# A change to a kernel

A Trainium2 kernel in Tile for eight cores. Each change is traced through the code before it is run; then its result is given, and at the end why.

## The inputs

From the reference program:

~~~python
kernel_name = 'mk_adj_ffn_d1_adj_r2_437445'
~~~

The reference program's inputs, by name, type and shape, before any split over the cores:

~~~text
x: bfloat16 [2048, 512]
adj: bfloat16 [2048, 2048]
L0_gnn_W_seq: bfloat16 [512, 512]
L0_gnn_a1: bfloat16 [32]
L0_gnn_a2: bfloat16 [32]
L0_gnn_W_out: bfloat16 [512, 512]
L0_gnn_b_out: bfloat16 [512]
L0_ffn_gate: bfloat16 [8, 512]
L0_ffn_corr_bias: bfloat16 [8]
L0_ffn_w1: bfloat16 [8, 256, 256]
L0_ffn_w2: bfloat16 [8, 256, 256]
L0_ffn_fc1_w: bfloat16 [256, 512]
L0_ffn_fc2_w: bfloat16 [512, 256]
L0_ffn_up_w: bfloat16 [2048, 512]
L0_ffn_down_w: bfloat16 [512, 2048]
~~~

## The kernel

This version passes the check below. Parts that the changes do not touch are left out, as marked.

~~~python
import contextlib
import numpy as np
import ml_dtypes
import concourse.tile as tile
import concourse.bass as bass
from concourse import mybir
from concourse.libnrt import logical_to_physical_core_id, get_dma_mask_from_physical, PhysicalAddress
A = mybir.AluOpType
ACT = mybir.ActivationFunctionType
AX = mybir.AxisListType
bf = mybir.dt.bfloat16
hf = mybir.dt.float16
f32 = mybir.dt.float32
G = [list(range(8))]
ALL = ("core_a", "core_b", "hbm")
NA = 7
NV = 16 - NA
NP = 4
IT = [(0, 96), (96, 96), (192, 64)]
SLIM = 7.5
WLIM = 2.4
def input_shard_spec():
    return {
        "x": (ALL, None),
        "adj": (ALL, None),
        "L0_ffn_up_w": (ALL, None),
        "L0_ffn_down_w": (None, ALL),
        "L0_ffn_w1": (ALL, None, None),
        "L0_ffn_w2": (ALL, None, None),
        "L0_ffn_fc1_w": (ALL, None),
        "L0_ffn_fc2_w": (ALL, None),
    }
def _consts(nc):
# ... lines 34 to 54 left out
    idx[:] = np.tile(-np.arange(8) * 2.4e-7, 2)[None]
# ... lines 56 to 63 left out
def exact_attention(tc, ins, xall, ident, Em, hid, acc, accl, zp):
    nc = tc.nc
    V, S, T = nc.vector, nc.scalar, nc.tensor
    pid = V.partition_id()
    with tc.sbuf_pool(name="ex1", bufs=1) as e1:
        adjn = e1.tile([128, 2048], bf, name="exadj")
        Wb = adjn[:].rearrange("p (k d) -> p k d", k=4)
        nc.sync.dma_start(out=Wb, in_=ins["L0_gnn_W_seq"].rearrange("(k p) d -> p k d", p=128))
        W = e1.tile([128, 4, 512], f32, name="exW")
        V.tensor_copy(out=W[:], in_=Wb)
        ab = e1.tile([128, 2, 32], bf, name="exab")
        for q, nm in enumerate(("L0_gnn_a1", "L0_gnn_a2")):
            nc.sync.dma_start(out=ab[:, q, :], in_=ins[nm].rearrange("(o d) -> o d", o=1).broadcast_to([128, 32]))
        af = e1.tile([128, 2, 32], f32, name="exaf")
        V.tensor_copy(out=af[:], in_=ab[:])
        idf = e1.tile([128, 128], f32, name="exid")
        V.tensor_copy(out=idf[:], in_=ident)
        Eh = e1.tile([16, 128], f32, name="exE")
        eps = e1.tile([128, 1], f32, name="exeps")
        V.memset(eps[:], 1e-5)
        seq = e1.tile([128, 16, 512], f32, name="exseq")
        s2T = e1.tile([16, 2048], f32, name="exs2T")
        sc = e1.tile([128, 2048], f32, name="exsc")
        one = e1.tile([128, 512], f32, name="exone")
        xn = e1.tile([128, 512], f32, name="exxn")
        xnT = e1.tile([128, 4, 128], f32, name="exxnT")
        st = e1.tile([128, 6], f32, name="exst")
        mv = e1.tile([128, 2], f32, name="exmv")
        rs = e1.tile([128, 1], f32, name="exrs")
        sn = e1.tile([128, 2, 16], f32, name="exsn")
        s1 = e1.tile([128, 256], f32, name="exs1")
        den = e1.tile([128, 1], f32, name="exden")
        sh = e1.tile([128, 16, 32], f32, name="exsh")
        src = e1.tile([128, 512], bf, name="exsrc")
        y = e1.tile([128, 512], f32, name="exy")
        pT = e1.tile([128, 4, 128], f32, name="expT")
        sj = e1.tile([16, 512], f32, name="exsj")
        o = e1.tile([128, 32], f32, name="exo")
        shv = sh[:].rearrange("p a b -> p (a b)")
        ps = zp.tile([128, 1024], f32, name="z")[:, 0:512].rearrange("p (a b) -> p a b", a=4)
        po = zp.tile([128, 1024], f32, name="z")[:, 0:512]
# ... lines 105 to 128 left out
        with tc.For_i(0, 32, 1) as ih:
            it = ih // 16
            h = ih % 16
            nc.sync.dma_start(out=adjn[:, None, :], in_=adjv[:, bass.ds(it, 1), :])
            V.tensor_scalar(out=adjn[:], in0=adjn[:], scalar1=-1.0, scalar2=None, op0=A.add)
            V.tensor_copy(out=Eh[:], in_=Em[0:16, bass.ds(h * 128, 128)])
            V.tensor_copy(out=den[:], in_=s1[:, bass.ds(pid * 32 + ih, 1)])
            V.tensor_copy(out=sh[:], in_=seq[:, :, bass.ds(h * 32, 32)])
            with tc.For_i(0, 4, 1) as c:
                V.tensor_copy(out=sj[:], in_=s2T[:, bass.ds(c * 512, 512)])
                T.matmul(po, lhsT=Eh[:], rhs=sj[:], start=True, stop=True)
                V.tensor_scalar(out=y[:], in0=po, scalar1=den[:, 0:1], scalar2=None, op0=A.add)
                V.scalar_tensor_tensor(out=sc[:, bass.ds(c * 512, 512)], in0=y[:], scalar=0.2, in1=y[:], op0=A.mult, op1=A.max)
            V.scalar_tensor_tensor(out=sc[:], in0=adjn[:], scalar=65500.0, in1=sc[:], op0=A.mult, op1=A.add)
            V.tensor_reduce(out=rs[:], in_=sc[:], axis=AX.X, op=A.max)
            V.tensor_scalar(out=rs[:], in0=rs[:], scalar1=-1.0, scalar2=None, op0=A.mult)
            S.activation(out=sc[:], in_=sc[:], func=ACT.Exp, bias=rs[:, 0:1], scale=1.0)
            V.tensor_reduce(out=rs[:], in_=sc[:], axis=AX.X, op=A.add)
            V.reciprocal(out=rs[:], in_=rs[:])
            V.memset(o[:], 0.0)
            with tc.For_i(0, 16, 1) as k:
                V.tensor_copy(out=y[:, 0:128], in_=sc[:, bass.ds(k * 128, 128)])
                V.tensor_copy(out=y[:, 128:160], in_=shv[:, bass.ds(k * 32, 32)])
                T.transpose(ps[:, 0, :], y[:, 0:128], idf[:])
                V.tensor_copy(out=pT[:, 0, :], in_=ps[:, 0, :])
                T.matmul(po[:, 0:32], lhsT=pT[:, 0, :], rhs=y[:, 128:160], start=True, stop=True)
                V.tensor_tensor(out=o[:], in0=o[:], in1=po[:, 0:32], op=A.add)
            V.tensor_scalar(out=hidv[:, bass.ds(ih * 32, 32)], in0=o[:], scalar1=rs[:, 0:1], scalar2=None, op0=A.mult)
        for it in range(2):
# ... lines 158 to 162 left out
def kernel(tc, ins, outs):
    nc = tc.nc
    V, S, P, T, Y = nc.vector, nc.scalar, nc.gpsimd, nc.tensor, nc.sync
    c_a, c_r, c_b, c_f0, c_f1, c_i = _consts(nc)
    c_f = [c_f0, c_f0, c_f1]
    with tc.sbuf_pool(name="w", bufs=1) as w:
        att_scope, pre_scope = contextlib.ExitStack(), contextlib.ExitStack()
        attp = att_scope.enter_context(tc.sbuf_pool(name="att", bufs=1))
        prep = pre_scope.enter_context(tc.sbuf_pool(name="presb", bufs=1))
        def wt(shape, dt, name):
            return w.tile(shape, dt, name=name)
        def wa(shape, dt, name):
            return attp.tile(shape, dt, name=name)
        def wp(shape, dt, name):
            return prep.tile(shape, dt, name=name)
# ... lines 178 to 184 left out
        negidx = wt([128, 16], f32, "negidx")
        ones = wt([128, 128], bf, "ones")
        epsc = wt([128, 1], f32, "epsc")
        identh = wt([128, 128], hf, "identh")
# ... lines 189 to 191 left out
        hid = wt([128, 2, 512], hf, "hid")
        bad = wt([128, 4], f32, "bad")
        mw = wt([128, 2], f32, "mw")
        badh = wt([128, 1], bf, "badh")
        flag = wt([1, 1], mybir.dt.int32, "flag")
        Wseq = wp([128, 4, 512], bf, "Wseq")
        Rep = wp([32, 128], bf, "Rep")
        av = wp([32, 2], bf, "av")
        wn_up = wp([128, 2, 512], bf, "wn_up")
        wn_dn = wp([128, 4, 256], bf, "wn_dn")
        wn_1 = wp([128, 2, 256], bf, "wn_1")
        wn_2 = wp([128, 2, 256], bf, "wn_2")
        wn_f1 = wp([32, 512], bf, "wn_f1")
        wn_f2 = wp([64, 256], bf, "wn_f2")
        gate = wp([8, 512], bf, "gate")
        xT0 = wp([128, 4, 256], bf, "xT0")
        WT = wp([128, 4, 512], bf, "WT")
        cs = wp([128, 512], f32, "cs")
        adjn = wp([128, 2, 2048], bf, "adjn")
        rT = wp([128, 256], hf, "rT")
        rn = wp([128, 3, 16], hf, "rn")
        seq = [wp([128, 512], f32, f"seq{t}") for t in range(2)]
        At = [wa([n + 32, 2048], bf, f"At{k}") for k, (_, n) in enumerate(IT)]
        D = [wa([n + 32, NA * n], hf, f"D{k}") for k, (_, n) in enumerate(IT)]
        adjT = wa([128, 16, 256], bf, "adjT")
        VSl = [wa([128, 528], hf, f"VSl{t}") for t in range(2)]
        SVl = wa([128, 2, 2 * NV + 2], hf, "SVl")
# ... lines 219 to 223 left out
        Tn = wa([32, 256], bf, "Tn")
        Bl = wa([128, 3328], bf, "Bl")
        R = wa([128, NV, 256], hf, "R")
        ident = ca[:, 0:128]
        maskA = ca[:, 128:256].rearrange("p (k c) -> p k c", k=4)
        E = Em[:].rearrange("p (h c) -> p h c", h=16)
        manual = contextlib.ExitStack()
        manual.enter_context(tc.manual_schedule())
        psum_scope = contextlib.ExitStack()
        adp = psum_scope.enter_context(tc.psum_pool(name="adp", bufs=3, reuse_waits="tile"))
        with tc.psum_pool(name="pre", bufs=5, reuse_waits="tile") as pre:
            dps = adp.tile([128, 512], f32, name="dps", tag="atp")
            def pt(shape, dt, name):
                return pre.tile(shape, dt, name=name, tag="pre")
            def idle(n, cols=512):
                for _ in range(n):
                    T.matmul(dps[:, 0:cols], lhsT=warm[:, 0:128], rhs=warm[:, 0:cols], start=True, stop=True)
            V.memset(warm[:], 0.0)
            V.memset(Em[:], 0.0)
            V.memset(rT[:], 0.0)
            S.dma_start(out=ca[:], in_=c_a[:, :])
            Y.dma_start(out=xt[:], in_=ins["x"].rearrange("(t p) d -> p t d", p=128))
            wsv = ins["L0_gnn_W_seq"].rearrange("(k p) d -> p k d", p=128)
            S.dma_start(out=Wseq[:, 0:2], in_=wsv[:, 0:2])
            Y.dma_start(out=Wseq[:, 2:4], in_=wsv[:, 2:4])
            Y.dma_start(out=av[:, 1:2], in_=ins["L0_gnn_a2"].rearrange("(p o) -> p o", o=1))
            S.preload_act_table_set("natural_log_exp_and_others")
            P.memset(epsc[:], 1e-5)
            P.dma_start(out=Rep[:], in_=c_r[:, :])
            P.dma_start(out=av[:, 0:1], in_=ins["L0_gnn_a1"].rearrange("(p o) -> p o", o=1))
            P.memset(ones[:], 1.0)
            for it in range(2):
                Y.dma_start(out=adjn[:, it, :], in_=ins["adj"][it * 128:it * 128 + 128, :])
            for k, (i0, n) in enumerate(IT):
                Y.dma_start(out=At[k][0:n, :], in_=ins["adj"][i0:i0 + n, :])
            Y.dma_start(out=Em[0:16, :], in_=c_b[:, :])
            for k, (i0, n) in enumerate(IT):
                Y.dma_start(out=D[k][n:n + 32, :], in_=c_f[k][:, :])
            Y.dma_start(out=wn_up[:], in_=ins["L0_ffn_up_w"].rearrange("(t p) d -> p t d", p=128))
            Y.dma_start(out=wn_dn[:], in_=ins["L0_ffn_down_w"].rearrange("(t p) f -> p t f", p=128))
            Y.dma_start(out=wn_1[:], in_=ins["L0_ffn_w1"][0].rearrange("(t p) f -> p t f", p=128))
            Y.dma_start(out=wn_2[:], in_=ins["L0_ffn_w2"][0].rearrange("(t p) f -> p t f", p=128))
            Y.dma_start(out=wn_f1[:], in_=ins["L0_ffn_fc1_w"][:, :])
            Y.dma_start(out=wn_f2[:], in_=ins["L0_ffn_fc2_w"][:, :])
            Y.dma_start(out=gate[:], in_=ins["L0_ffn_gate"][:, :])
            Y.dma_start(out=Wout[:], in_=ins["L0_gnn_W_out"].rearrange("(k p) d -> p k d", p=128))
            Y.dma_start(out=bout[:], in_=ins["L0_gnn_b_out"].rearrange("(o d) -> o d", o=1))
            Y.dma_start(out=cbias[:], in_=ins["L0_ffn_corr_bias"].rearrange("(o d) -> o d", o=1).broadcast_to([128, 8]))
            Y.dma_start(out=negidx[:], in_=c_i[:, :])
            coll = tc.collective(
# ... lines 274 to 278 left out
            if True:
                V.tensor_copy(out=identh[:], in_=ident)
                V.memset(SVl[:, :, 2 * NV + 1:2 * NV + 2], 0.0)
                st = [wp([128, 6], f32, f"st{t}") for t in range(2)]
                mv = [wp([128, 2], f32, f"mv{t}") for t in range(2)]
                nm = [wp([128, 1], f32, f"nm{t}") for t in range(2)]
                rs = [wp([128, 1], f32, f"rs{t}") for t in range(2)]
                idle(6)
                xps = [pt([128, 4, 128], bf, f"xtp{t}") for t in range(2)]
                for t in range(2):
                    for dt in range(4):
                        T.transpose(xps[t][:, dt, :], xt[:, t, dt * 128:(dt + 1) * 128], ident)
                    S.copy(out=xT0[:, :, t * 128:(t + 1) * 128], in_=xps[t][:])
                for t in range(2):
                    V.bn_stats(out=st[t][:], in_=xt[:, t, :])
# ... lines 294 to 299 left out
                for t in range(2):
                    S.activation(out=rs[t][:], in_=rs[t][:], func=ACT.Exp, scale=-0.5)
                idle(4, 256)
                wps = [pt([128, 2, 512], bf, f"wtp{kk}") for kk in range(2)]
                for dt in range(4):
                    for kt in range(4):
                        T.transpose(wps[kt // 2][:, kt % 2, dt * 128:(dt + 1) * 128], Wseq[:, dt, kt * 128:(kt + 1) * 128], ident)
                arep = pt([128, 2], f32, "arep")
                T.matmul(arep[:], lhsT=Rep[:], rhs=av[:], start=True, stop=True)
                acol = wp([128, 2], f32, "acol")
                Ab = wp([128, 4, 32], bf, "Ab")
                S.copy(out=WT[:, 0, :], in_=wps[0][:, 0, :])
                V.tensor_copy(out=WT[:, 2, :], in_=wps[1][:, 0, :])
                S.copy(out=WT[:, 1, :], in_=wps[0][:, 1, :])
                V.tensor_copy(out=WT[:, 3, :], in_=wps[1][:, 1, :])
                V.tensor_copy(out=acol[:], in_=arep[:])
                for q in range(2):
                    V.tensor_scalar(out=Ab[:, :, q * 16:q * 16 + 16], in0=maskA[:, :, q * 16:q * 16 + 16], scalar1=acol[:, q:q + 1], scalar2=None, op0=A.mult)
                csp = pt([128, 512], f32, "csp")
                for dt in range(4):
                    T.matmul(csp[:], lhsT=ones[:], rhs=Wseq[:, dt, :], start=(dt == 0), stop=(dt == 3))
                S.copy(out=cs[:], in_=csp[:])
                sq = wp([128, 512], f32, "sq")
                cn = wp([128, 4], f32, "cn")
                def square(kt):
                    S.activation(out=sq[:], in_=WT[:, kt, :], func=ACT.Square, accum_out=cn[:, kt:kt + 1])
                square(0)
                idle(3, 256)
                wap = pt([128, 4, 32], f32, "wap")
                for dt in range(4):
                    for kt in range(4):
                        T.matmul(wap[:, dt, :], lhsT=WT[:, kt, dt * 128:(dt + 1) * 128], rhs=Ab[:, kt, :], start=(kt == 0), stop=(kt == 3))
                Wa = wp([128, 2, 4, 32], bf, "Wa")
                V.tensor_copy(out=Wa[:, 0], in_=wap[:])
                V.tensor_tensor(out=Wa[:, 1], in0=wap[:], in1=Wa[:, 0], op=A.subtract)
                sps = []
                def seq_mm(t):
                    sp = pt([128, 512], f32, f"sp{t}")
                    for dt in range(4):
                        T.matmul(sp[:], lhsT=xT0[:, dt, t * 128:(t + 1) * 128], rhs=Wseq[:, dt, :], start=(dt == 0), stop=(dt == 3))
                    sps.append(sp)
                seq_mm(0)
                cwp_ = pt([128, 32], f32, "cwp_")
                for q in range(2):
                    for dt in range(4):
                        T.matmul(cwp_[:], lhsT=ones[:], rhs=Wa[:, q, dt, :], start=(q + dt == 0), stop=(q + dt == 4))
                snp = pt([128, 2, 32], f32, "snp")
                for t in range(2):
                    for q in range(2):
                        for dt in range(4):
                            T.matmul(snp[:, t, :], lhsT=xT0[:, dt, t * 128:(t + 1) * 128], rhs=Wa[:, q, dt, :], start=(q + dt == 0), stop=(q + dt == 4))
                seq_mm(1)
                V.scalar_tensor_tensor(out=seq[0][:], in0=cs[:], scalar=nm[0][:, 0:1], in1=sps[0][:], op0=A.mult, op1=A.add)
                csa = wp([128, 32], f32, "csa")
                S.copy(out=csa[:], in_=cwp_[:])
                square(1)
                ss = [wp([128, 32], f32, f"ss{t}") for t in range(2)]
                tf = [wp([128, 16], f32, f"tf{t}") for t in range(2)]
                v2 = [wp([128, 16], f32, f"v2{t}") for t in range(2)]
# ... lines 359 to 362 left out
                for t in range(2):
                    V.scalar_tensor_tensor(out=ss[t][:], in0=csa[:], scalar=nm[t][:, 0:1], in1=snp[:, t, :], op0=A.mult, op1=A.add)
                for t in range(2):
                    V.tensor_scalar(out=ss[t][:], in0=ss[t][:], scalar1=rs[t][:, 0:1], scalar2=None, op0=A.mult)
# ... lines 367 to 380 left out
                def adj_mm(n):
                    for _ in range(n):
                        q, jj, it = adj_todo.pop(0)
                        if len(ap) <= q:
                            ap.append(adp.tile([128, 4, 256], bf, name="atp", tag="atp"))
                        j = q * 4 + jj
                        T.transpose(ap[q][:, jj, it * 128:(it + 1) * 128], adjn[:, it, j * 128:(j + 1) * 128], ident)
                def adj_copy(q, eng):
                    eng(out=adjT[:, q * 4:q * 4 + 4, :], in_=ap[q][:])
                blocks = []
                blocks += [(dt * 256 + ft * 128, wn_up[:, ft, dt * 128:(dt + 1) * 128], 128) for dt in range(4) for ft in range(2)]
                blocks += [(1024 + ft * 512 + dt * 128, wn_dn[:, dt, ft * 128:(ft + 1) * 128], 128) for ft in range(2) for dt in range(4)]
                blocks += [(2048 + lt * 256 + nt * 128, wn_1[:, nt, lt * 128:(lt + 1) * 128], 128) for lt in range(2) for nt in range(2)]
                blocks += [(2560 + nt * 256 + lt * 128, wn_2[:, lt, nt * 128:(nt + 1) * 128], 128) for nt in range(2) for lt in range(2)]
                blocks += [(3072 + dt * 32, wn_f1[:, dt * 128:(dt + 1) * 128], 32) for dt in range(4)]
                blocks += [(3200 + lt * 64, wn_f2[:, lt * 128:(lt + 1) * 128], 64) for lt in range(2)]
                blocks += [(3328 + dt * 8, gate[:, dt * 128:(dt + 1) * 128], 8) for dt in range(4)]
                def weights(i, ps):
                    c0 = i * 1024
                    while blocks and blocks[0][0] < c0 + 1024:
                        c, src, kp = blocks.pop(0)
                        T.transpose(ps[:, c - c0:c - c0 + kp], src, ident[0:kp, 0:kp])
                    return ps
                adj_mm(8)
                for t in range(2):
                    V.tensor_scalar(out=tb[t][:, 0], in0=tf[t][:], scalar1=-1.0, scalar2=None, op0=A.mult)
                tTp = pt([32, 256], bf, "tTp")
                for t in range(2):
                    V.scalar_tensor_tensor(out=tb[t][:, 1], in0=tf[t][:], scalar=-1.0, in1=tb[t][:, 0], op0=A.mult, op1=A.subtract)
                    T.transpose(tTp[:, t * 128:(t + 1) * 128], tb[t][:].rearrange("p a b -> p (a b)"), ident)
                for t in range(2):
                    V.tensor_reduce(out=SVl[:, t, 2 * NV:2 * NV + 1], in_=ss[t][:], axis=AX.X, op=A.max, apply_absolute_value=True)
                for t in range(2):
                    V.tensor_scalar(out=v2r[t][:], in0=v2[t][:], scalar1=rs[t][:, 0:1], scalar2=None, op0=A.mult)
                S.copy(out=Tn[:], in_=tTp[:])
                inc_s = cc.remote_dma_broadcast_einops(SV8[:].rearrange("p r t c -> p r (t c)"), SVl[:].rearrange("p t c -> p (t c)"),
                                                       remote_sem=cc.sems[7], repeat="R p f -> S p R f")
# ... lines 418 to 423 left out
                for t in range(2):
                    T.transpose(rTp[:, t * 128:(t + 1) * 128], rh[t][:], identh[:])
                S.copy(out=rT[0:16, :], in_=rTp[:])
                adj_copy(0, S.copy)
                adj_mm(8)
                inc = {}
                def values(t):
                    V.tensor_tensor(out=vsv[t][:, :, 0:32], in0=seq[t][:].rearrange("p (h e) -> p h e", e=32),
                                    in1=v2r[t][:, :, None].broadcast_to([128, 16, 32]), op=A.mult)
                    inc[1 + t] = cc.remote_dma_broadcast_einops(VS8[t][:], VSl[t][:], remote_sem=cc.sems[1 + t], repeat="R p f -> S p R f")
                def weighted(t):
                    P.tensor_tensor(out=TVl[t][:].rearrange("p (h e) -> p h e", e=33), in0=vsv[t][:, 0:NA, :],
                                    in1=SVs[:, t, :][:, :, None].broadcast_to([128, NA, 33]), op=A.mult)
                    inc[3 + t] = cc.remote_dma_broadcast_einops(TV8[t][:], TVl[t][:], remote_sem=cc.sems[3 + t], repeat="R p f -> S p R f")
                values(0)
                V.scalar_tensor_tensor(out=seq[1][:], in0=cs[:], scalar=nm[1][:, 0:1], in1=sps[1][:], op0=A.mult, op1=A.add)
                weighted(0)
                values(1)
# ... lines 442 to 448 left out
                def diag(k, eng):
                    i0, n = IT[k]
                    eng.tensor_tensor(out=D[k][0:n, :].rearrange("p (h i) -> p h i", h=NA),
                                      in0=identh[0:n, None, 0:n].broadcast_to([n, NA, n]),
                                      in1=rn[0:n, k, 0:NA][:, :, None].broadcast_to([n, NA, n]), op=A.mult)
                diag(0, V)
                diag(1, P)
                for hh in range(0, NV, 2):
                    m = min(2, NV - hh)
                    if hh == 8:
                        idle(1)
                    ps = pt([128, 2, 256], f32, f"Rp{hh}")
                    for q in range(m):
                        T.matmul(ps[:, q, :], lhsT=E[:, NA + hh + q, :], rhs=rT[:], start=True, stop=True)
                    S.copy(out=R[:, hh:hh + m, :], in_=ps[:, 0:m, :])
                diag(2, V)
                idle(2)
                adj_mm(8)
                cc.wait_inc(cc.sems[7], inc_s, acquire=[SV8[:]])
                cc.wait_inc(cc.sems[0], inc_t, acquire=[a[n:n + 32, :] for a, (_, n) in zip(At, IT)])
                cc.wait_inc(cc.sems[1], inc[1], acquire=[VS8[0][:]])
        with tc.psum_pool(name="z", bufs=2, reuse_waits="tile") as zp, tc.psum_pool(name="wtr", bufs=1, reuse_waits="tile") as wtr:
            pb = pre_scope.enter_context(tc.sbuf_pool(name="pb", bufs=3, reuse_waits="tile"))
            seen = set()
            def accum(it, h0, h1, lhsT, rhs):
                bank = 2 if h0 == 15 else it
                first = bank not in seen
                seen.add(bank)
                out = accl[:, it, :] if h0 == 15 else acc[it][:, h0 * 33:h1 * 33]
                T.matmul(out, lhsT=lhsT, rhs=rhs, start=first, stop=True, skip_group_check=True)
            order = [(t, r) for t in range(2) for r in range(8)]
            NS = len(order)
            lin = [(t, r, it) for t, r in order for it in range(2)]
            prev, late, small = None, None, []
            for n_ in range(NS):
                chunks = [[], [], []]
# ... lines 485 to 488 left out
                if n_ < NS:
                    t, r = order[n_]
                    jt = r * 2 + t
                    Pm = pb.tile([128, 16, 256], hf, name="Pm")
                    npool = NP if n_ < NS - 1 else 2
                    def cut(h0, h1):
                        V.tensor_tensor(out=Pm[:, h0:h1, :].rearrange("p h (i u) -> p h i u", u=2), in0=R[:, h0 - NA:h1 - NA, :].rearrange("p h (i u) -> p h i u", u=2),
                                        in1=SV8[:, r, t, 2 * (h0 - NA):2 * (h1 - NA)].rearrange("p (h u) -> p h u", u=2)[:, :, None, :].broadcast_to([128, h1 - h0, 128, 2]), op=A.max)
                    def mask(eng, h0, h1, Pm=Pm, jt=jt):
                        eng.tensor_tensor(out=Pm[:, h0:h1, :], in0=Pm[:, h0:h1, :], in1=adjT[:, jt, None, :].broadcast_to([128, h1 - h0, 256]), op=A.mult)
                    if n_ == 0:
                        cut(NA, NA + npool)
                        mask(P, NA, NA + npool)
                        cut(NA + npool, 16)
                    else:
                        cut(NA, 16)
                        mask(P, NA, NA + npool)
                    if n_ == 1:
                        adj_copy(2, V.tensor_copy)
                    if late is not None:
                        late()
                    for _ in range(2):
                        if small:
                            small.pop(0)()
                    def late(mask=mask, h0=NA + npool):
                        mask(V, h0, 16)
                if n_ == 1:
                    acc = [adp.tile([128, 495], f32, name=f"acc{k}", tag="atp") for k in range(2)]
                    acct = adp.tile([128, 72], f32, name="accl", tag="atp")
                    accl = acct[:, 0:66].rearrange("p (t e) -> p t e", t=2)
                    deg = acct[:, 66:70]
                for k, (i0, n) in enumerate(IT):
                    if n_ < NS:
                        z = zp.tile([128, 1024], f32, name="z")
                        tot = NA * n
                        if n_ == 0 and k == 0:
                            T.matmul(z[:, 0:512], lhsT=warm[:, 0:128], rhs=warm[:], start=True, stop=True)
                        for c0 in range(0, tot, 512):
                            c1 = min(tot, c0 + 512)
                            T.matmul(z[:, c0:c1], lhsT=At[k][:, jt * 128:(jt + 1) * 128], rhs=D[k][:, c0:c1], start=True, stop=True)
                        S.activation(out=Pm[:, 0:NA, i0:i0 + n], in_=z[:, 0:tot].rearrange("p (h i) -> p h i", h=NA), func=ACT.Relu)
                        if n_ == 0 and k == 0:
                            adj_mm(8)
                    if prev is not None:
                        for it, h in chunks[k]:
                            accum(it, h, h + 1, pm_[:, h, it * 128:it * 128 + 128], VS8[tp][:, rp_, h * 33:(h + 1) * 33])
                    if n_ >= 2 and k < 2:
                        for _ in range(1 + (n_ in (3, 4, 5, 6) and k == 0)):
                            if lin:
                                tl, rl, it = lin.pop(0)
                                accum(it, 0, NA, adjT[:, rl * 2 + tl, it * 128:it * 128 + 128], TV8[tl][:, rl, :])
                if n_ == 0:
                    adj_copy(3, S.copy)
                if n_ in (1, 3, 5):
                    b = n_ // 2
                    S.copy(out=Bl[:, b * 1024:b * 1024 + 1024], in_=wps_[:])
                if n_ in (0, 2, 4, 6):
                    wps_ = weights(n_ // 2, wtr.tile([128, 1024], bf, name="wtr"))
                if n_ == 7:
                    S.copy(out=Bl[:, 3072:3328], in_=wps_[:, 0:256])
                    S.copy(out=gT[:].rearrange("p k e -> p (k e)"), in_=wps_[:, 256:288])
                if n_ == 1:
                    cc.wait_inc(cc.sems[3], inc[3], acquire=[TV8[0][:]])
                if n_ == 2:
                    inc_x = cc.remote_dma_broadcast_einops(
                        xall[:].rearrange("p r t d -> p r (t d)"), xt[:].rearrange("p t d -> p (t d)"), remote_sem=cc.sems[6], repeat="R p f -> S p R f")
                    cc.wait_inc(cc.sems[2], inc[2], acquire=[VS8[1][:]])
                    cc.wait_inc(cc.sems[4], inc[4], acquire=[TV8[1][:]])
                if n_ == 8:
                    inc_b = cc.remote_dma_broadcast_einops(B8[:], Bl[:], remote_sem=cc.sems[5], repeat="R p f -> S p R f")
                if n_ in (7, 8):
                    square(n_ - 5)
                if 2 <= n_ < 10:
                    for j in range((n_ - 2) * 2, (n_ - 2) * 2 + 2):
                        for it in range(2):
                            T.matmul(deg[:, it:it + 1], lhsT=adjT[:, j, it * 128:it * 128 + 128], rhs=ones[:, 0:1], start=False, stop=True, skip_group_check=True)
                if n_ == 8:
                    sx = wt([128, 2], f32, "sx")
                    small.append(lambda: V.tensor_reduce(out=mw[:, 0:1], in_=cn[:], axis=AX.X, op=A.max))
                    small.append(lambda: V.tensor_reduce(out=sx[:, 0:1], in_=SV8[:, :, 0, 2 * NV], axis=AX.X, op=A.max))
                    small.append(lambda: V.tensor_scalar(out=bad[:, 2:3], in0=mw[:, 0:1], scalar1=WLIM, scalar2=None, op0=A.is_gt))
                    small.append(lambda: V.tensor_reduce(out=sx[:, 1:2], in_=SV8[:, :, 1, 2 * NV], axis=AX.X, op=A.max))
                    small.append(lambda: V.tensor_scalar(out=mw[:], in0=sx[:], scalar1=SLIM, scalar2=None, op0=A.is_gt))
                if n_ == 11:
                    small.append(lambda: V.tensor_scalar(out=bad[:, 0:2], in0=deg[:, 0:2], scalar1=0.5, scalar2=None, op0=A.is_lt))
                    small.append(lambda: V.tensor_tensor(out=bad[:, 3:4], in0=mw[:, 0:1], in1=mw[:, 1:2], op=A.add))
                    small.append(lambda: V.tensor_reduce(out=mw[:, 0:1], in_=bad[:], axis=AX.X, op=A.add))
                    small.append(lambda: V.tensor_copy(out=badh[:], in_=mw[:, 0:1]))
                if n_ == 13:
                    assert not small
                    T.matmul(deg[0:1, 2:3], lhsT=badh[:], rhs=ones[:, 0:1], start=False, stop=True, skip_group_check=True)
                if n_ == 14:
                    small.append(lambda: V.tensor_copy(out=flag[:], in_=deg[0:1, 2:3]))
                prev = (Pm, t, r, npool)
            late()
            rv = nc.values_load(flag[0:1, 0:1], min_val=0, max_val=1024)
            pm_, tp, rp_, np_ = prev
            for it in range(2):
                for tl, rl, i2 in [l for l in lin if l[2] == it]:
                    accum(it, 0, NA, adjT[:, rl * 2 + tl, it * 128:it * 128 + 128], TV8[tl][:, rl, :])
                if it == 0:
                    for i2 in range(2):
# ... lines 591 to 598 left out
            att_scope.close()
            with tc.If(rv > 0):
                exact_attention(tc, ins, xall, ident, Em, hid, acc, accl, zp)
            rc = [wt([128, 16], f32, f"rc{it}") for it in range(2)]
            for it in range(2):
# ... lines 604 to 608 left out
                V.tensor_tensor(out=hv[:, 0:15, :], in0=av_[:, :, 0:32], in1=rc[it][:, 0:15, None].broadcast_to([128, 15, 32]), op=A.mult)
        psum_scope.close()
        postp = att_scope.enter_context(tc.sbuf_pool(name="postsb", bufs=1, reuse_waits="tile"))
        rot = att_scope.enter_context(tc.sbuf_pool(name="rot", bufs=3, reuse_waits="tile"))
        def wq(shape, dt, name):
            return postp.tile(shape, dt, name=name)
# ... lines 615 to 628 left out
        with tc.psum_pool(name="pup", bufs=3, reuse_waits="tile") as pup, tc.psum_pool(name="ptr", bufs=2, reuse_waits="tile") as ptr, \
                tc.psum_pool(name="ppw", bufs=2, reuse_waits="tile") as ppw, tc.psum_pool(name="psm", bufs=1, reuse_waits="tile") as psm, \
                tc.manual_schedule(engines={mybir.EngineType.PE, mybir.EngineType.Activation, mybir.EngineType.DVE, mybir.EngineType.Pool}):
            dp2 = psm.tile([128, 512], f32, name="dps2", tag="sm")
            def idle(n, cols=256):
                for _ in range(n):
                    T.matmul(dp2[:, 0:cols], lhsT=warm[:, 0:128], rhs=warm[:, 0:cols], start=True, stop=True)
            pw = [ppw.tile([128, 512], f32, name="pw", tag="pw") for _ in range(2)]
            ex = [rot.tile([128, 512], f32, name="ex") for _ in range(2)]
# ... lines 638 to 642 left out
            for t in range(2):
                T.matmul(pw[t][:], lhsT=ones[0:1, :], rhs=bout[:], start=True, stop=False)
            def h_transpose(t, eng):
                ps = ptr.tile([128, 4, 128], hf, name="tr", tag="tr")
                for k in range(4):
                    T.transpose(ps[:, k, :], hid[:, t, k * 128:(k + 1) * 128], identh[:])
                eng(out=hidT[:, :, t * 128:(t + 1) * 128], in_=ps[:])
            def above(t):
                V.scalar_tensor_tensor(out=x1[:, t, :], in0=pw[t][:], scalar=0.0, in1=xm1[:, t, :], op0=A.max, op1=A.add)
            def project(t):
                for k in range(4):
                    T.matmul(pw[t][:], lhsT=hidT[:, k, t * 128:(t + 1) * 128], rhs=Wout[:, k, :], start=False, stop=(k == 3))
                above(t)
                S.activation(out=ex[t][:], in_=pw[t][:], func=ACT.Exp)
            for t in range(2):
                P.tensor_scalar(out=xm1[:, t, :], in0=xt[:, t, :], scalar1=-1.0, scalar2=None, op0=A.add)
            V.memset(x1[:, 0, :], 0.0)
            h_transpose(0, S.copy)
            idle(3)
            h_transpose(1, V.tensor_copy)
            project(0)
# ... lines 664 to 668 left out
            def below(t, **kw):
                V.scalar_tensor_tensor(out=x1[:, t, :], in0=ex[t][:], scalar=1.0, in1=x1[:, t, :], op0=A.min, op1=A.add, **kw)
            def rstd(t, var, scale):
                S.activation(out=rs[t][:], in_=var, func=ACT.Ln, bias=epsc[:, 0:1], scale=scale)
                S.activation(out=rs[t][:], in_=rs[t][:], func=ACT.Exp, scale=-0.5)
            def normal(t):
                V.tensor_scalar(out=xh[:, t, :], in0=x1[:, t, :], scalar1=nmu[t][:, 0:1], scalar2=rs[t][:, 0:1], op0=A.add, op1=A.mult)
            def residue(t):
                V.tensor_scalar(out=nm2[t][:], in0=nmu[t][:], scalar1=rs[t][:, 0:1], scalar2=None, op0=A.mult)
                S.activation(out=xf[t][:], in_=x1[:, t, :], func=ACT.Identity, bias=nm2[t][:, 0:1], scale=rs[t][:, 0:1])
            def residue2(t):
                V.tensor_tensor(out=xl[:, t, :], in0=xf[t][:], in1=xh[:, t, :], op=A.subtract)
            def transposed(src, dst, t, eng):
                ps = ptr.tile([128, 4, 128], hf, name="tr", tag="tr")
                for k in range(4):
                    T.transpose(ps[:, k, :], src[:, t, k * 128:(k + 1) * 128], identh[:])
                eng(out=dst[:, :, t * 128:(t + 1) * 128], in_=ps[:])
# ... lines 686 to 705 left out
            lp = pup.tile([128, 2, 256], f32, name="up", tag="up")
# ... lines 707 to 710 left out
            def up_group(m, eng):
                ps = pup.tile([128, 2, 256], f32, name="up", tag="up")
                for ft in range(2):
                    for k in range(4):
                        T.matmul(ps[:, ft, :], lhsT=B8[:, m, k * 256 + ft * 128:k * 256 + ft * 128 + 128], rhs=xT[:, k, :], start=(k == 0), stop=(k == 3))
                ru = rot.tile([128, 512], bf, name="ru")
                S.activation(out=ru[:], in_=ps[:].rearrange("p a b -> p (a b)"), func=ACT.Relu)
                eng.tensor_tensor(out=hs[:, 2 * m:2 * m + 2, :].rearrange("p a b -> p (a b)"), in0=ru[:], in1=ru[:], op=A.mult)
            def expert_up(e):
                ps = pup.tile([128, 2, 256], f32, name="up", tag="up")
                for nt in range(2):
                    for lt in range(2):
                        T.matmul(ps[:, nt, :], lhsT=B8[:, e, 2048 + lt * 256 + nt * 128:2048 + lt * 256 + nt * 128 + 128], rhs=lat[:, lt, :], start=(lt == 0), stop=(lt == 1))
                ru = rot.tile([128, 2, 256], bf, name="ru2")
                S.activation(out=ru[:], in_=ps[:], func=ACT.Relu)
                V.tensor_tensor(out=he[:, e, :, :], in0=ru[:], in1=ru[:], op=A.mult)
            def weigh(e):
                V.tensor_tensor(out=he[:, e], in0=he[:, e], in1=cwb[:, e, None, :].broadcast_to([128, 2, 256]), op=A.mult)
            lgp = psm.tile([128, 2, 8], f32, name="lgp", tag="sm")
# ... lines 730 to 739 left out
                def sm(shape, name, dt=f32):
                    return wq(shape, dt, name)
# ... lines 742 to 826 left out
            cwp = psm.tile([8, 2, 128], bf, name="cwp", tag="sm")
# ... lines 828 to 831 left out
            cwd = nc.dram_tensor("cwd", [8, 256], bf)
# ... lines 833 to 839 left out
            cps = [ppw.tile([128, 256], f32, name="pw", tag="pw") for lt in range(2)]
            def expert_down(e):
                for lt in range(2):
                    for nt in range(2):
                        T.matmul(cps[lt][:], lhsT=B8[:, e, 2560 + nt * 256 + lt * 128:2560 + nt * 256 + lt * 128 + 128], rhs=he[:, e, nt, :],
                                 start=(e == 0 and nt == 0), stop=(e == 7 and nt == 1))
            pieces = [(0, 0, 256), (0, 256, 512), (1, 0, 256), (1, 256, 512)]
            ops = {}
            def shared_down(i, m0, m1):
                t, d0, d1 = pieces[i]
                if i not in ops:
                    ops[i] = pup.tile([128, 256], f32, name="up", tag="up")
                for m in range(m0, m1):
                    c = 1024 + (m % 2) * 512
                    T.matmul(ops[i][:, 0:d1 - d0], lhsT=hs[:, m, t * 128:(t + 1) * 128], rhs=B8[:, m // 2, c + d0:c + d1], start=(m == 0), stop=False)
# ... lines 855 to 887 left out
~~~

## The check

Each version is built for the chip and then run in the instruction-level simulator with its race detector on. The run must end, and the outputs must be finite and agree with the reference within bounds. A version can fail by a data race, a semaphore race, a deadlock, NaN or inf, wrong values, a read of memory that it has not written, or a refusal by the build. The simulator fills memory that was never written with NaN and refuses most reads of bytes that still belong to an earlier tile. Tile gives a tile its slot at its first write; tiles of one tag take their slots in the order in which the code first writes them, while other ready work may be reordered; a deadlock over slots is found when the kernel is built.

## Change 1, to the kernel above

~~~diff
--- before.py
+++ after.py
@@ -231,7 +231,8 @@
         manual.enter_context(tc.manual_schedule())
         psum_scope = contextlib.ExitStack()
         adp = psum_scope.enter_context(tc.psum_pool(name="adp", bufs=3, reuse_waits="tile"))
-        with tc.psum_pool(name="pre", bufs=5, reuse_waits="tile") as pre:
+        wtr = psum_scope.enter_context(tc.psum_pool(name="wtr", bufs=1, reuse_waits="tile"))
+        with tc.psum_pool(name="pre", bufs=4, reuse_waits="tile") as pre:
             dps = adp.tile([128, 512], f32, name="dps", tag="atp")
             def pt(shape, dt, name):
                 return pre.tile(shape, dt, name=name, tag="pre")
@@ -252,6 +253,7 @@
             P.dma_start(out=Rep[:], in_=c_r[:, :])
             P.dma_start(out=av[:, 0:1], in_=ins["L0_gnn_a1"].rearrange("(p o) -> p o", o=1))
             P.memset(ones[:], 1.0)
+            Y.dma_start(out=wn_up[:], in_=ins["L0_ffn_up_w"].rearrange("(t p) d -> p t d", p=128))
             for it in range(2):
                 Y.dma_start(out=adjn[:, it, :], in_=ins["adj"][it * 128:it * 128 + 128, :])
             for k, (i0, n) in enumerate(IT):
@@ -259,7 +261,6 @@
             Y.dma_start(out=Em[0:16, :], in_=c_b[:, :])
             for k, (i0, n) in enumerate(IT):
                 Y.dma_start(out=D[k][n:n + 32, :], in_=c_f[k][:, :])
-            Y.dma_start(out=wn_up[:], in_=ins["L0_ffn_up_w"].rearrange("(t p) d -> p t d", p=128))
             Y.dma_start(out=wn_dn[:], in_=ins["L0_ffn_down_w"].rearrange("(t p) f -> p t f", p=128))
             Y.dma_start(out=wn_1[:], in_=ins["L0_ffn_w1"][0].rearrange("(t p) f -> p t f", p=128))
             Y.dma_start(out=wn_2[:], in_=ins["L0_ffn_w2"][0].rearrange("(t p) f -> p t f", p=128))
@@ -283,6 +284,20 @@
                 mv = [wp([128, 2], f32, f"mv{t}") for t in range(2)]
                 nm = [wp([128, 1], f32, f"nm{t}") for t in range(2)]
                 rs = [wp([128, 1], f32, f"rs{t}") for t in range(2)]
+                blocks = []
+                blocks += [(dt * 256 + ft * 128, wn_up[:, ft, dt * 128:(dt + 1) * 128], 128) for dt in range(4) for ft in range(2)]
+                blocks += [(1024 + ft * 512 + dt * 128, wn_dn[:, dt, ft * 128:(ft + 1) * 128], 128) for ft in range(2) for dt in range(4)]
+                blocks += [(2048 + lt * 256 + nt * 128, wn_1[:, nt, lt * 128:(lt + 1) * 128], 128) for lt in range(2) for nt in range(2)]
+                blocks += [(2560 + nt * 256 + lt * 128, wn_2[:, lt, nt * 128:(nt + 1) * 128], 128) for nt in range(2) for lt in range(2)]
+                blocks += [(3072 + dt * 32, wn_f1[:, dt * 128:(dt + 1) * 128], 32) for dt in range(4)]
+                blocks += [(3200 + lt * 64, wn_f2[:, lt * 128:(lt + 1) * 128], 64) for lt in range(2)]
+                blocks += [(3328 + dt * 8, gate[:, dt * 128:(dt + 1) * 128], 8) for dt in range(4)]
+                def weights(i, ps):
+                    c0 = i * 1024
+                    while blocks and blocks[0][0] < c0 + 1024:
+                        c, src, kp = blocks.pop(0)
+                        T.transpose(ps[:, c - c0:c - c0 + kp], src, ident[0:kp, 0:kp])
+                    return ps
                 idle(6)
                 xps = [pt([128, 4, 128], bf, f"xtp{t}") for t in range(2)]
                 for t in range(2):
@@ -315,6 +330,14 @@
                 V.tensor_copy(out=acol[:], in_=arep[:])
                 for q in range(2):
                     V.tensor_scalar(out=Ab[:, :, q * 16:q * 16 + 16], in0=maskA[:, :, q * 16:q * 16 + 16], scalar1=acol[:, q:q + 1], scalar2=None, op0=A.mult)
+                dg = wp([128, 2], f32, "dg")
+                tree = [adjn[:]]
+                for u in range(6):
+                    src, n = tree[-1], 1024 >> u
+                    j0 = (8, 4, 8, 10, 11)[u] if u < 5 else 0
+                    dst = wp([128, 2, n], bf, "tree")[:] if u == 5 else adjT[:].rearrange("p j i -> p (j i)")[:, j0 * 256:j0 * 256 + 2 * n].rearrange("p (t c) -> p t c", t=2)
+                    P.tensor_tensor(out=dst.bitcast(mybir.dt.uint32), in0=src[:, :, 0:n].bitcast(mybir.dt.uint32), in1=src[:, :, n:2 * n].bitcast(mybir.dt.uint32), op=A.add)
+                    tree.append(dst)
                 csp = pt([128, 512], f32, "csp")
                 for dt in range(4):
                     T.matmul(csp[:], lhsT=ones[:], rhs=Wseq[:, dt, :], start=(dt == 0), stop=(dt == 3))
@@ -324,7 +347,7 @@
                 def square(kt):
                     S.activation(out=sq[:], in_=WT[:, kt, :], func=ACT.Square, accum_out=cn[:, kt:kt + 1])
                 square(0)
-                idle(3, 256)
+                wup = weights(0, wtr.tile([128, 1024], bf, name="wtr"))
                 wap = pt([128, 4, 32], f32, "wap")
                 for dt in range(4):
                     for kt in range(4):
@@ -349,6 +372,8 @@
                         for dt in range(4):
                             T.matmul(snp[:, t, :], lhsT=xT0[:, dt, t * 128:(t + 1) * 128], rhs=Wa[:, q, dt, :], start=(q + dt == 0), stop=(q + dt == 4))
                 seq_mm(1)
+                S.copy(out=Bl[:, 0:512], in_=wup[:, 0:512])
+                V.tensor_copy(out=Bl[:, 512:1024], in_=wup[:, 512:1024])
                 V.scalar_tensor_tensor(out=seq[0][:], in0=cs[:], scalar=nm[0][:, 0:1], in1=sps[0][:], op0=A.mult, op1=A.add)
                 csa = wp([128, 32], f32, "csa")
                 S.copy(out=csa[:], in_=cwp_[:])
@@ -387,20 +412,6 @@
                         T.transpose(ap[q][:, jj, it * 128:(it + 1) * 128], adjn[:, it, j * 128:(j + 1) * 128], ident)
                 def adj_copy(q, eng):
                     eng(out=adjT[:, q * 4:q * 4 + 4, :], in_=ap[q][:])
-                blocks = []
-                blocks += [(dt * 256 + ft * 128, wn_up[:, ft, dt * 128:(dt + 1) * 128], 128) for dt in range(4) for ft in range(2)]
-                blocks += [(1024 + ft * 512 + dt * 128, wn_dn[:, dt, ft * 128:(ft + 1) * 128], 128) for ft in range(2) for dt in range(4)]
-                blocks += [(2048 + lt * 256 + nt * 128, wn_1[:, nt, lt * 128:(lt + 1) * 128], 128) for lt in range(2) for nt in range(2)]
-                blocks += [(2560 + nt * 256 + lt * 128, wn_2[:, lt, nt * 128:(nt + 1) * 128], 128) for nt in range(2) for lt in range(2)]
-                blocks += [(3072 + dt * 32, wn_f1[:, dt * 128:(dt + 1) * 128], 32) for dt in range(4)]
-                blocks += [(3200 + lt * 64, wn_f2[:, lt * 128:(lt + 1) * 128], 64) for lt in range(2)]
-                blocks += [(3328 + dt * 8, gate[:, dt * 128:(dt + 1) * 128], 8) for dt in range(4)]
-                def weights(i, ps):
-                    c0 = i * 1024
-                    while blocks and blocks[0][0] < c0 + 1024:
-                        c, src, kp = blocks.pop(0)
-                        T.transpose(ps[:, c - c0:c - c0 + kp], src, ident[0:kp, 0:kp])
-                    return ps
                 adj_mm(8)
                 for t in range(2):
                     V.tensor_scalar(out=tb[t][:, 0], in0=tf[t][:], scalar1=-1.0, scalar2=None, op0=A.mult)
@@ -456,7 +467,7 @@
                 for hh in range(0, NV, 2):
                     m = min(2, NV - hh)
                     if hh == 8:
-                        idle(1)
+                        wps_ = weights(1, wtr.tile([128, 1024], bf, name="wtr"))
                     ps = pt([128, 2, 256], f32, f"Rp{hh}")
                     for q in range(m):
                         T.matmul(ps[:, q, :], lhsT=E[:, NA + hh + q, :], rhs=rT[:], start=True, stop=True)
@@ -467,7 +478,7 @@
                 cc.wait_inc(cc.sems[7], inc_s, acquire=[SV8[:]])
                 cc.wait_inc(cc.sems[0], inc_t, acquire=[a[n:n + 32, :] for a, (_, n) in zip(At, IT)])
                 cc.wait_inc(cc.sems[1], inc[1], acquire=[VS8[0][:]])
-        with tc.psum_pool(name="z", bufs=2, reuse_waits="tile") as zp, tc.psum_pool(name="wtr", bufs=1, reuse_waits="tile") as wtr:
+        with tc.psum_pool(name="z", bufs=2, reuse_waits="tile") as zp:
             pb = pre_scope.enter_context(tc.sbuf_pool(name="pb", bufs=3, reuse_waits="tile"))
             seen = set()
             def accum(it, h0, h1, lhsT, rhs):
@@ -533,17 +544,17 @@
                         for it, h in chunks[k]:
                             accum(it, h, h + 1, pm_[:, h, it * 128:it * 128 + 128], VS8[tp][:, rp_, h * 33:(h + 1) * 33])
                     if n_ >= 2 and k < 2:
-                        for _ in range(1 + (n_ in (3, 4, 5, 6) and k == 0)):
+                        for _ in range(1 + (n_ in (4, 7, 9, 11) and k == 0)):
                             if lin:
                                 tl, rl, it = lin.pop(0)
                                 accum(it, 0, NA, adjT[:, rl * 2 + tl, it * 128:it * 128 + 128], TV8[tl][:, rl, :])
                 if n_ == 0:
                     adj_copy(3, S.copy)
-                if n_ in (1, 3, 5):
-                    b = n_ // 2
+                if n_ in (1, 5):
+                    b = 1 + n_ // 5
                     S.copy(out=Bl[:, b * 1024:b * 1024 + 1024], in_=wps_[:])
-                if n_ in (0, 2, 4, 6):
-                    wps_ = weights(n_ // 2, wtr.tile([128, 1024], bf, name="wtr"))
+                if n_ in (3, 6):
+                    wps_ = weights(n_ // 3 + 1, wtr.tile([128, 1024], bf, name="wtr"))
                 if n_ == 7:
                     S.copy(out=Bl[:, 3072:3328], in_=wps_[:, 0:256])
                     S.copy(out=gT[:].rearrange("p k e -> p (k e)"), in_=wps_[:, 256:288])
@@ -558,10 +569,6 @@
                     inc_b = cc.remote_dma_broadcast_einops(B8[:], Bl[:], remote_sem=cc.sems[5], repeat="R p f -> S p R f")
                 if n_ in (7, 8):
                     square(n_ - 5)
-                if 2 <= n_ < 10:
-                    for j in range((n_ - 2) * 2, (n_ - 2) * 2 + 2):
-                        for it in range(2):
-                            T.matmul(deg[:, it:it + 1], lhsT=adjT[:, j, it * 128:it * 128 + 128], rhs=ones[:, 0:1], start=False, stop=True, skip_group_check=True)
                 if n_ == 8:
                     sx = wt([128, 2], f32, "sx")
                     small.append(lambda: V.tensor_reduce(out=mw[:, 0:1], in_=cn[:], axis=AX.X, op=A.max))
@@ -569,8 +576,9 @@
                     small.append(lambda: V.tensor_scalar(out=bad[:, 2:3], in0=mw[:, 0:1], scalar1=WLIM, scalar2=None, op0=A.is_gt))
                     small.append(lambda: V.tensor_reduce(out=sx[:, 1:2], in_=SV8[:, :, 1, 2 * NV], axis=AX.X, op=A.max))
                     small.append(lambda: V.tensor_scalar(out=mw[:], in0=sx[:], scalar1=SLIM, scalar2=None, op0=A.is_gt))
-                if n_ == 11:
-                    small.append(lambda: V.tensor_scalar(out=bad[:, 0:2], in0=deg[:, 0:2], scalar1=0.5, scalar2=None, op0=A.is_lt))
+                if n_ == 10:
+                    small.append(lambda: V.tensor_reduce(out=dg[:], in_=tree[-1].bitcast(mybir.dt.uint32), axis=AX.X, op=A.max))
+                    small.append(lambda: V.tensor_scalar(out=bad[:, 0:2], in0=dg[:], scalar1=0.5, scalar2=None, op0=A.is_lt))
                     small.append(lambda: V.tensor_tensor(out=bad[:, 3:4], in0=mw[:, 0:1], in1=mw[:, 1:2], op=A.add))
                     small.append(lambda: V.tensor_reduce(out=mw[:, 0:1], in_=bad[:], axis=AX.X, op=A.add))
                     small.append(lambda: V.tensor_copy(out=badh[:], in_=mw[:, 0:1]))
~~~

### Trace

1. The hunks in order.
 - a: `wtr` (1 bank) moves into `psum_scope`; `pre` falls from 5 slots to 4.
 - b, c: the `wn_up` load moves earlier on the Y queue.
 - d, i: `blocks` and `weights` are defined earlier.
 - e: new `dg`, `tree`; six Pool uint32 adds over `adjn`, with scratch in `adjT`.
 - f: `idle(3, 256)` becomes `weights(0, ...)` into `wup`.
 - g: `Bl[:, 0:512]` is copied by ScalarE, `Bl[:, 512:1024]` by VectorE.
 - j: `idle(1)` becomes `weights(1, ...)`.
 - k: the later `with` keeps only `zp`.
 - l: extra `lin` pops move to trips 4, 7, 9, 11; `wps_` copies and fills get new trips.
 - m: the `deg` matmuls over `adjT` go.
 - n: `small` gets five entries at trip 10 instead of four at 11.

2. PSUM space. In the first phase adp 3 + wtr 1 + pre 4 = 8 banks. In the second, `z` is [128,1024] f32 = 4 KiB = 2 banks, times 2 bufs = 4, plus 3 + 1 = 8. `psum_scope.close()` comes before `pup` 3 + `ptr` 2 + `ppw` 2 + `psm` 1 = 8. Nesting stays last-in first-out: adp, wtr, then pre or z. Space fits exactly.

3. Can four `pre` slots deadlock? In the printed lines, first writes run xtp0, xtp1, wtp0, wtp1, arep, csp, wap, sp0, cwp_, snp, sp1, tTp, then rTp and Rp0 to Rp8.
 - arep takes the place of xtp0 and csp that of xtp1; both `S.copy` reads stand earlier.
 - wap follows wtp0 (WT 0 and 1 copied); sp0 follows wtp1 (WT 2 and 3 copied).
 - cwp_ follows arep (`acol` copied); snp follows csp (`cs` copied); sp1 follows wap (both `Wa` lines precede `seq_mm(0)`).
 - At tTp the four live tiles are sp0, cwp_, snp, sp1. sp0's reader, the `seq[0]` line, comes before tTp, as do `csa` and the `ss` lines that free cwp_ and snp.
 - sp1 is held until the `seq[1]` line after `values(0)`, and the Rp loop starts after that. Rp0 to Rp6 can take slots that earlier tiles free; Rp8 follows an Rp copy.
 Every needed release is emitted before the write that needs it. Lines 367-380, 418-423 and 442-448 are partly unseen; another short-lived tile there would still find a freed slot.

4. Slots of `wtr`. wup is filled before `wap` and read after `seq_mm(1)`; `weights(1)` comes at hh == 8. Its tile is read at n_ == 1 with b = 1 + 1//5 = 1, so Bl 1024:2048. At n_ = 3, `weights(2)`; at n_ = 5, b = 2, Bl 2048:3072. At n_ = 6, `weights(3)`; at n_ = 7 the 256 and 32 remaining columns. `blocks` is ascending in offset: 8, 8, 8, then 10 entries ending at 3352 + 8 = 3360, column 288. All of `Bl` is written before `inc_b` at n_ = 8.

5. Do the two wup copies collide? wup is 2 KiB, one bank, and ScalarE and VectorE both read it. The Trainium skill's PSUM page says even two reads in one bank and quadrant collide. But both are accesses to one tile on two engines, and Tile serializes a same-bank pair of engines within a tensor; the manual schedule fixes order and leaves semaphores to Tile. The cost is time, not a conflict.

6. The tree's indices. u=0: adjn halves of 1024, to adjT blocks 8..15 (2048 elements). u=1: n=512, blocks 4..7. u=2: n=256, reads 4..7, writes 8 and 9 (level 0 is already consumed). u=3: n=128, block 10. u=4: n=64, first half of block 11. u=5: n=32, to the tile `tree` [128,2,32]. No destination overlaps its own source. Every offset and row is even, so the uint32 views are aligned. The real contents arrive through `adj_copy`, emitted later (q 0 after rTp, 2 at n_=1, 3 at n_=0; q 1's is in left-out lines), so Tile orders them behind the Pool accesses; no printed matmul or mask reads adjT before its copy.

7. Are the values right? Operands are SBUF, legal for Pool, and the GPSIMD page states that an add with all operands one 32-bit integer dtype is exact and wrapping. Taking entries as 0 or 1, the use as a mask, bf16 1.0 is 0x3F80 = 127·2^7. A word after 64 summands is a·127·2^7 + b·127·2^23 mod 2^32 with a, b ≤ 64. Could it wrap to zero? That needs a·127 divisible by 2^16, so a = 0, then b·127 divisible by 2^9, so b = 0. Zero means exactly an empty set. The max over [128,2,16] goes into `dg` [128,2]; VectorE's fp32 rounding cannot turn a positive word into less than 0.5. Same test as the old degree.

8. Lifetime of `dg` and `tree`: both in `presb`, like `cn`, which is read from trip 9. `pb` is entered on the same `pre_scope` and `Pm` is read through the end of the loop, so the scope is still open at trips 11 and 12.

9. `small`, pops at most two per trip, before the appends. n_=8: 5 in. n_=9: 3 left. n_=10: 1 left, then 6. n_=11: 4 (dg reduce done). n_=12: 2 (`is_lt`, bad[3]). n_=13: 0 after the reduce and `badh`. The assertion holds and badh is written before its matmul. bad[2] is written at trip 10, mw's flags at 11, read at 12: order kept.

10. `lin`: 14 trips of 2 plus 4 extras = 32, all popped, none left. t = 1 entries start at pop 17, trip 9; sems[4] is awaited at n_ = 2. At n_ = 2 the first pops use TV8[0], awaited at n_ = 1.

11. Removing the `deg` matmuls: does `deg[0:1, 2:3]` still start clean? It is column 68 with start=False. The bank's first accl write has start=True through `seen`, clearing the bank's bits in those quadrants, and the removed matmuls wrote only columns 66 and 67. Its exact chunk lies in left-out lines 485-488, which the diff does not touch. Columns 66, 67 have no reader left.

12. `dps`: idle(6) still writes it first and idle(2) last, before ap2 is written. Moved DMA: `wn_up` has the same writer and its transposes wait on it through Tile. The added SBUF is about a hundred bytes.

13. No fault found. The riskiest new access is the Pool scratch in `adjT`, closed by the later `adj_copy` writes to the same tile; next is four `pre` slots, closed by `seq[1]` being emitted before the Rp loop. Forecast: the check is met.

Verdict before the run: it passes the check (chance of passing: 83 in 100).

### Result

The version passed the check.

## Why change 1 passed

A near version was refused by the build:

~~~text
AssertionError: tensor_tensor on nc.gpsimd: max with in0 dt.bfloat16, in1 dt.bfloat16 and out dt.bfloat16 has no Pool-engine datapath: with a floating-point out the Pool engine runs only pow, or add, subtract and mult on floating-point inputs (neuron-cc: NCC_IBIR766 "the Pool engine only supports pow/add/subtract/mult for float TensorTensor", or NCC_IXCG966 / NCC_IXCG083 when in0 is a 32- or 64-bit integer); use nc.vector.tensor_tensor
~~~

From that version to this one:

~~~diff
--- before.py
+++ after.py
@@ -335,6 +335,7 @@
                 for u in range(6):
                     src, n = tree[-1], 1024 >> u
-                    dst = adjT[:, 8:16, :].rearrange("p j i -> p (j i)")[:, 0:2 * n].rearrange("p (t c) -> p t c", t=2) if u == 0 else wp([128, 2, n], bf, f"tree{u}")[:]
-                    P.tensor_tensor(out=dst, in0=src[:, :, 0:n], in1=src[:, :, n:2 * n], op=A.max)
+                    j0 = (8, 4, 8, 10, 11)[u] if u < 5 else 0
+                    dst = wp([128, 2, n], bf, "tree")[:] if u == 5 else adjT[:].rearrange("p j i -> p (j i)")[:, j0 * 256:j0 * 256 + 2 * n].rearrange("p (t c) -> p t c", t=2)
+                    P.tensor_tensor(out=dst.bitcast(mybir.dt.uint32), in0=src[:, :, 0:n].bitcast(mybir.dt.uint32), in1=src[:, :, n:2 * n].bitcast(mybir.dt.uint32), op=A.add)
                     tree.append(dst)
                 csp = pt([128, 512], f32, "csp")
@@ -576,6 +577,6 @@
                     small.append(lambda: V.tensor_reduce(out=sx[:, 1:2], in_=SV8[:, :, 1, 2 * NV], axis=AX.X, op=A.max))
                     small.append(lambda: V.tensor_scalar(out=mw[:], in0=sx[:], scalar1=SLIM, scalar2=None, op0=A.is_gt))
-                if n_ == 11:
-                    small.append(lambda: V.tensor_reduce(out=dg[:], in_=tree[-1], axis=AX.X, op=A.max))
+                if n_ == 10:
+                    small.append(lambda: V.tensor_reduce(out=dg[:], in_=tree[-1].bitcast(mybir.dt.uint32), axis=AX.X, op=A.max))
                     small.append(lambda: V.tensor_scalar(out=bad[:, 0:2], in0=dg[:], scalar1=0.5, scalar2=None, op0=A.is_lt))
                     small.append(lambda: V.tensor_tensor(out=bad[:, 3:4], in0=mw[:, 0:1], in1=mw[:, 1:2], op=A.add))
~~~

The place most likely to break was the tree's engine and operator. It runs on Pool, and the near version wrote `P.tensor_tensor(out=dst, ..., op=A.max)` on bf16. The build refused it: with a floating-point out, Pool runs only pow, add, subtract and mult. That rule comes from the message.

This version reads both inputs and writes the output through `.bitcast(mybir.dt.uint32)` with `op=A.add`. The Trainium skill's GPSIMD page says such an add, all one 32-bit integer dtype, is exact and wraps.

The test survives the change of operator because it only asks whether any entry is present. If the mask entries are 0 or 1, each uint32 word packs two bf16 patterns; 64 summands give a·127·2^7 + b·127·2^23 modulo 2^32, with a and b at most 64. That is zero only when both are zero. The near version's bf16 view of `tree[-1]` would misread such sums, so the reduce is also bitcast.

The scratch in `adjT` is harmless: levels land in blocks 8–15, 4–7, 8–9, 10 and half of 11, none over its own source, and `adj_copy` later rewrites those blocks (its call for blocks 4–7 is in left-out lines). Tile orders those writes behind the Pool accesses. The last level has its own tile, `tree`, because it is read at trip 11, after `adj_copy` has rewritten blocks 8–15.

The trace in hindsight. The forecast was right. Steps 6 and 7 decided it: uint32 add is legal on Pool, no level overwrites its source, and the packed sum cannot wrap to zero. Step 3's finding that the four `pre` slots do not deadlock also held.

Step 12 is loose where it says "The added SBUF is about a hundred bytes": `tree` [128,2,32] bf16 takes 128 bytes per partition and `dg` 8, so 136 before padding.

Step 9's pop counts agree with the printed lines: 5 entries at trip 8, 3 left at trip 9, 6 after the appends at trip 10, then 4, 2 and 0. The near version appended its five entries at trip 11, which would have left one at the `assert not small` of trip 13; the move to trip 10 removes that second fault, which its build did not reach.

Step 7 assumed 0 or 1 entries, which the input lines do not print. Steps 3, 6 and 11 leaned on left-out lines; the pass shows that nothing there broke in the simulator. Nothing here was run on a chip.

To carry over. When an elementwise reduction moves to Pool, check that the operator is allowed for the operands' dtype, and if it becomes an integer add on packed bf16 words, prove that the sum cannot wrap to the value being tested.
